# A change to a kernel

A Trainium2 kernel in raw Bass. Each change is traced through the code before it is run; then its result is given, and at the end why.

## The inputs

From the reference program:

~~~python
kernel_name = 'mk_conv_preact_d4_conv_nchw128_4a3cc7'
~~~

The reference program's inputs, by name, type and shape:

~~~text
x: float32 [8, 128, 64, 64]
L0_conv_conv_w: float32 [64, 64, 3, 3]
L0_conv_conv_b: float32 [64]
L0_conv_expand_w: float32 [64, 128]
L0_conv_concat_w: float32 [128, 64]
L0_conv_concat_b: float32 [64]
L0_conv_ln_g: float32 [64]
L0_conv_ln_b: float32 [64]
L0_conv_in_w: float32 [64, 256]
L0_conv_in_b: float32 [256]
L0_conv_conv1d_w: float32 [3, 128]
L0_conv_conv1d_b: float32 [128]
L0_conv_xproj_w: float32 [128, 36]
L0_conv_dt_w: float32 [4, 128]
L0_conv_dt_b: float32 [128]
L0_conv_A_log: float32 [128, 16]
L0_conv_D_ssm: float32 [128]
L0_conv_out_w: float32 [128, 64]
L0_conv_out_b: float32 [64]
L1_conv_w_down: float32 [128, 128, 9]
L1_conv_w_up: float32 [128, 128, 9]
L1_conv_w_right: float32 [128, 128, 9]
L1_conv_w_left: float32 [128, 128, 9]
L2_conv_w1: float32 [128, 128, 5, 1]
L2_conv_w3: float32 [128, 1, 3, 1]
L2_conv_w4: float32 [128, 3, 1, 8]
L3_conv_offset_w: float32 [27, 128, 3, 3]
L3_conv_offset_b: float32 [27]
L3_conv_dcn_w: float32 [128, 128, 3, 3]
L3_conv_dcn_b: float32 [128]
L3_conv_gamma: float32 [128]
L3_conv_beta: float32 [128]
~~~

## The kernel

This version passes the check below. Parts that the changes do not touch are left out, as marked.

~~~python
from contextlib import ExitStack
import concourse.bass as bass
import numpy as np
from concourse import mybir
F32 = mybir.dt.float32
F32R = mybir.dt.float32r
U32 = mybir.dt.uint32
ALU = mybir.AluOpType
ACT = mybir.ActivationFunctionType
AX_X = mybir.AxisListType.X
P = 128
B, H, W = 8, 64, 64
HW = H * W
CH = 512
# ... lines 15 to 20 left out
TAPS = 9
# ... lines 22 to 24 left out
def after(eng, sem, k, lag=0):
    eng.wait_ge(sem, k + (1 + CREDIT - lag))
def apart(eng, passed):
    eng.sem_inc(passed, 1)
def host_constants():
# ... lines 30 to 34 left out
    for half in (0, HALF):
        centre[:HALF, half:half + HALF] = np.eye(HALF) - 1.0 / HALF
# ... lines 37 to 47 left out
def group_norm_scales(nc, ctx_outer, G, summed=False):
    with ExitStack() as ctx:
# ... lines 50 to 58 left out
        with nc.Block() as block:
            @block.vector
            def _(dve):
                if summed:
                    for half in (4, 2, 1):
                        if half < 4:
                            dve.wait_ge(s_step, S + 3 - half)
                        x = G.sums[:].rearrange("p b a c -> p (b a) c")
                        nc.vector.tensor_tensor(x[:, :, 0:half], x[:, :, 0:half], x[:, :, half:2 * half], ALU.add).then_inc(s_step, 1)
# ... lines 68 to 90 left out
            def _(pe):
# ... lines 92 to 95 left out
            def _(act):
                act.wait_ge(s_step, S + B + 6)
                nc.scalar.activation(mv[:, :, 0], mean[:, 1, :], ACT.Sqrt, bias=G.eps5[:, 0:1]).then_inc(s_std, 1)
def layer1(nc, G, outer, x1_dram):
# ... lines 100 to 103 left out
    with ExitStack() as ctx:
        def sb(name, shape, dt=F32):
            return ctx.enter_context(nc.sbuf_tensor(name, shape, dt))
        def sem(name):
            return ctx.enter_context(nc.semaphore(name))
# ... lines 109 to 136 left out
        with nc.Block() as block:
            @block.sync
            def _(sp):
# ... lines 140 to 150 left out
            def _(pool):
# ... lines 152 to 164 left out
            def _(act):
# ... lines 166 to 212 left out
            def _(pe):
# ... lines 214 to 229 left out
            def _(dve):
# ... lines 231 to 262 left out
class Layer2Weights:
    def __init__(self, nc, G, outer, ctx):
        def sb(where, name, shape):
            return where.enter_context(nc.sbuf_tensor(name, shape, F32))
# ... lines 267 to 270 left out
        self.landed = ctx.enter_context(nc.semaphore("c_weights_landed"))
        self.made = ctx.enter_context(nc.semaphore("c_weights_made"))
    def load(self, sp):
        d = self.G.d
        sp.dma_start(self.w1[:], d["l2_w1"]).then_inc(self.landed, 16)
        sp.dma_start(self.w3[:].rearrange("p a o -> p (a o)"), d["l2_w3"].to_broadcast([P, K3 * P])).then_inc(self.landed, 16)
        sp.dma_start(self.w4g[:], d["l2_w4"]).then_inc(self.landed, 16)
    def make(self, pool):
        w7, edge, w4, w1, w3, tmp = self.G.w7, self.G.edge, self.G.w4, self.w1, self.w3, self.tmp
        pool.wait_ge(self.landed, 48)
# ... lines 281 to 301 left out
def load_images_and_weights(nc, G, T, x_dram, clear):
    with ExitStack() as ctx:
        def sb(name, shape, dt=F32):
            return ctx.enter_context(nc.sbuf_tensor(name, shape, dt))
# ... lines 306 to 316 left out
        s_zero, s_ld, s_mm, s_v, s_hw, s_st = [ctx.enter_context(nc.semaphore(f"w0_{n}"))
                                               for n in ("zero", "landed", "products", "made", "halves_landed", "stats")]
# ... lines 319 to 321 left out
        with nc.Block() as block:
            @block.gpsimd
            def _(pool):
# ... lines 325 to 334 left out
            def _(sp):
# ... lines 336 to 358 left out
            def _(pe):
# ... lines 360 to 370 left out
            def _(act):
# ... lines 372 to 374 left out
            def _(dve):
# ... lines 376 to 414 left out
        with nc.Block() as block:
            @block.sync
            def _(sp):
                for half in (0, HALF):
                    sp.dma_start(T.scale_hw[half:half + HALF, :], G.rstd[HALF:P, :]).then_inc(s_hw, 16)
                    sp.dma_start(T.shift_hw[half:half + HALF, :], G.shift[HALF:P, :]).then_inc(s_hw, 16)
                sp.wait_ge(s_hw, 64)
def layer0(nc, G, x_dram, x1_dram, c_dram):
# ... lines 423 to 427 left out
    with ExitStack() as ctx:
        def sb(name, shape, dt=F32):
            return ctx.enter_context(nc.sbuf_tensor(name, shape, dt))
# ... lines 431 to 476 left out
        def sem(name):
            q = ctx.enter_context(nc.semaphore("m_" + name))
            credited.append(q)
            return q
# ... lines 481 to 495 left out
        s.passed = ctx.enter_context(nc.semaphore("m_waits_passed"))
# ... lines 497 to 537 left out
        def front_act(g, b, c, what):
            act, par = nc.scalar, c % 2
            if what == "norm":
                act.wait_ge(s.xa[par], g * 16 + (32 - 16 * par))
                after(act, s.out, g, 4)
                apart(act, s.passed)
# ... lines 544 to 557 left out
            if what == "pad":
                act.wait_ge(s.xbl[par], g * 16 + (32 - 16 * par))
                after(act, s.out, g, 2)
                apart(act, s.passed)
# ... lines 562 to 647 left out
        def program(eng, at, chunk, front, finish, before=lambda: None):
# ... lines 649 to 670 left out
        with nc.Block() as block:
            @block.sync
            def _(sp):
                def x_centre(g, b, c):
                    after(sp, s.norm, g, 2)
                    apart(sp, s.passed)
# ... lines 677 to 681 left out
                def x_hw(g, b, c):
# ... lines 683 to 685 left out
                    apart(sp, s.passed)
# ... lines 687 to 695 left out
                def store(g, c):
                    after(sp, s.add, g)
                    apart(sp, s.passed)
                    sp.dma_start(x1_dram[:, bass.ds(g * CH, CH)], res[:, c % 2, :]).then_inc(s.stored, 16)
                def spread_C(g, c):
                    after(sp, s.c_out, g)
                    apart(sp, s.passed)
                    sp.dma_start(c_dram[c % 2].rearrange("o (n t) -> (o n) t", t=CH), c_out[:, c % 2, :]).then_inc(s.c_stored, 16)
                    sp.wait_ge(s.c_stored, 16 * g + (16 + CREDIT))
                    apart(sp, s.passed)
# ... lines 706 to 709 left out
                def reload(b):
                    apart(sp, s.passed)
                    sp.dma_start(G.X[:, bass.ds(b, 1), :].rearrange("p o f -> p (o f)"),
                                 x1_dram[:, bass.ds(b * HW, HW)]).then_inc(G.x_landed[b], 16)
                def image(b, first=False, reloading=False, last=False):
# ... lines 715 to 718 left out
                    for c in range(NCH):
# ... lines 720 to 722 left out
                        if c >= 2 or not first:
                            sp.wait_ge(s.stored, 16 * g - 16)
                            apart(sp, s.passed)
                            after(sp, s.squares, 2 * g - 3)
                            apart(sp, s.passed)
# ... lines 728 to 759 left out
            def _(pe):
# ... lines 761 to 785 left out
                def chunk(g, b, c, prev, parts_ahead):
                    tap = taps(g, c)
                    for n in range(NS):
# ... lines 789 to 798 left out
                        for _ in range(CONV_AT.get(n, 0)):
# ... lines 800 to 808 left out
            def _(act):
# ... lines 810 to 823 left out
                def statistics(g, b, c):
                    after(act, s.add, g)
                    apart(act, s.passed)
# ... lines 827 to 829 left out
                    apart(act, s.passed)
# ... lines 831 to 850 left out
            def _(pool):
# ... lines 852 to 870 left out
            def _(dve):
# ... lines 872 to 899 left out
def layers2_and_3(nc, G, x1_dram, x3_dram, out):
    E = W + 1
    NT = CH // P
    NG = TAPS * NT
    DEEP = 3
    BEHIND = 2
    RING, ring = DEEP * NT, G.ring
# ... lines 907 to 933 left out
    for i in range(NCH):
        at = T_AT + NT * i
# ... lines 936 to 943 left out
    ALL = NCH * TAPS
    NORM_STEPS = ((0, 5), (5, 9), (9, GN))
    ADD_AT = {T_AT - 1 + 5 * i: i for i in range(NCH)}
    X1_LOAD = {max(0, 5 * i - 6) // 2: i for i in range(1, NCH)}
    FIRST_NORM_AT = max(T_INDEX) + 1
    assert max(ADD_AT) < FIRST_NORM_AT and FIRST_NORM_AT + 2 < ALL
    with ExitStack() as ctx:
        def sb(name, shape, dt=F32):
            return ctx.enter_context(nc.sbuf_tensor(name, shape, dt))
        def sem(name):
            return ctx.enter_context(nc.semaphore(name))
        table = G.table
        base = sb("d_base", [P, 2, NCH, NG])
        off_w = sb("d_off_w", [P, TAPS + 1, QUAD])
        off_b = sb("d_off_b", [P, 1])
        dcn_w = sb("d_dcn_w", [P, TAPS, P])
        vecs = sb("d_vecs", [P, 3])
        w7, edge, w4 = G.w7, G.edge, G.w4
        s_const, s_zero, s_border = sem("d_constants"), sem("d_zeros"), sem("d_border_zeroed")
        with ExitStack() as ctx2:
            def sb2(name, shape, dt=F32):
                return ctx2.enter_context(nc.sbuf_tensor(name, shape, dt))
            def bank(name, shape):
                return ctx2.enter_context(nc.psum_tensor(name, shape, F32))
            xn2 = sb2("l2_xn", [P, 2, ROWS + 2 * PADH, WP])
            gate = sb2("l2_gate", [P, CH])
            zero = sb2("d_zero", [P, PADH * WP])
            st3 = sb2("d_stats", [P, NCH * 6])
            mv3 = sb2("d_mv", [P, 2])
            mom, gm = sb2("d_moments", [P, 2]), sb2("d_group_moments", [P, 2])
            t3 = sb2("d_gn_tmp", [P, 2])
            norms = sb2("d_norms", [P, 2, 2])
            x1 = gate
            xn = sb2("d_xn", [P, 2, (ROWS + 3) * E + 2])
            om_s = sb2("d_om", [P, CH])
            tT = sb2("d_tT", [P, 2, 4 * P])
            mask = sb2("d_mask", [P, NG])
            V, F, T1 = (sb2(f"d_{n}", [P, 2, NG]) for n in ("V", "F", "T1"))
            I = sb2("d_I", [P, 2, NG], mybir.dt.int32)
            WT = sb2("d_WT", [P, 2, 2, NG])
            J = sb2("d_J", [P, NG])
            tb = sb2("d_table_base", [P, 1])
            IDX = sb2("d_idx", [P, NCH, NG], U32)
            W4 = sb2("d_w4", [P, NCH, NG * 4])
            idx_now = sb2("d_idx_now", [P, 2, NG], U32)
            w_now = sb2("d_w_now", [P, 2, NG * 4])
            R = sb2("d_mix", [P, 3, NT, P])
            samp = sb2("d_samp", [P, 3, CH])
            ps_a = bank("l_ps_a", [P, CH])
            ps_b = bank("l_ps_b", [P, NT, P])
            ps_c = bank("l_ps_c", [P, CH])
            ps_om = ps_c[:, 0:NT * NO].rearrange("p (t o) -> p t o", o=NO)
            acc = bank("d_acc", [P, NT, P])
            ps_s = [bank(f"d_ps_s{i}", [P, NT, P]) for i in range(3)]
            ps_out = bank("d_ps_out", [P, CH])
            s_offs = sem("d_offsets_out")
            s_omT = sem("d_offsets_turned")
            s_tabT = sem("d_table_turned")
            s_tT = sem("d_table_tile_out")
            s_tab = [sem(f"d_table_stored{i}") for i in range(TILES)]
            s_math = sem("d_index_steps")
            s_mix, s_acc = sem("d_mixed"), sem("d_mix_steps")
            s_turn = sem("d_samples_turned")
            s_samp = sem("d_samples_out")
            s_dcn = sem("d_taps_summed")
            s_out = sem("d_output_kept")
            s_xn2, s_t4, s_gate = sem("c_xn_ready"), sem("c_gate_summed"), sem("c_gate_copied")
            s_t3, s_prod, s_x, s_st2 = sem("c_conv_done"), sem("c_product"), sem("c_x_updated"), sem("c_stats")
            s_add, s_st1 = sem("c_x1_added"), sem("c_x1_stats")
            s_gn, s_gm, s_sd = sem("d_gn_steps"), sem("d_gn_moments"), sem("d_gn_deviation")
            s_xn, s_conv, s_mask = sem("d_xn_ready"), sem("d_offsets_summed"), sem("d_mask")
            credited = (s_offs, s_omT, s_tabT, s_tT, s_math, s_mix, s_turn, s_samp, s_dcn, s_out, s_xn2, s_t4, s_gate,
                        s_t3, s_prod, s_x, s_st2, s_add, s_st1, s_gn, s_gm, s_sd, s_xn, s_conv, s_mask)
            s_x3 = sem("c_x3_stored")
            s_x1 = sem("c_x1_landed")
            def table_tile(s, m):
                if s.sampling or m % TILES < 2:
                    return tT[:, m % 2, :]
                return samp[:, m % 2, :]
            def table_bank(s, m):
                return ps_b if s.sampling or m % 2 == 0 else ps_s[0]
            s_wnow, s_inow, s_r0, s_st = sem("d_w_now"), sem("d_idx_now"), sem("d_corner0"), sem("d_stats")
            s_passed, s_passed_dve, s_passed_act = (sem(f"d_waits_passed{n}") for n in ("", "_dve", "_act"))
            s_land = [sem(f"d_tap_landed{i}") for i in range(DEEP)]
            s_tb = sem("d_table_base_set")
            XV = G.X[:].rearrange("p b (h w) -> p b h w", h=H)
            XF = G.X[:].rearrange("p b f -> p (b f)")
            SF = G.stats[:].rearrange("p b c s -> p (b c) s")
            SI = G.stats[:].rearrange("p b c s -> p b (c s)")
            class Pass:
                def __init__(self, p, sampling=True, preparing=True, first=False, adding=True):
                    self.p, self.sampling, self.preparing, self.first = p, sampling, preparing, first
                    self.adding = preparing and adding
                    self.q = p + 1
                def ahead(self, at, n):
                    if self.preparing and n in at:
                        return self.q, at[n]
                    if self.sampling and n + ALL in at:
                        return self.p, at[n + ALL]
                    return None
            def passes(eng, image, end=lambda: None):
                image(Pass(-1, sampling=False))
                image(Pass(0, first=True))
                with eng.Fori(1, B - 2) as p:
                    image(Pass(p))
                image(Pass(B - 2, adding=False))
                image(Pass(B - 1, preparing=False))
                end()
            with nc.Block() as block:
                @block.sync
                def _(sp):
                    def load_x1(q, i):
                        gA = NCH * q + i
                        after(sp, s_add, gA, 1)
                        apart(sp, s_passed)
                        sp.dma_start(x1[:], x1_dram[:, bass.ds(CH * gA, CH)]).then_inc(s_x1, 16)
                    for s in credited:
                        sp.sem_inc(s, CREDIT)
                    sp.sem_inc(s_add, NCH)
                    for dst, n in ((base[:].rearrange("p a c k -> p (a c k)"), "base"), (off_w[:], "off_w"),
                                   (off_b[:], "off_b"), (dcn_w[:], "dcn_w"), (vecs[:, 0:1], "dcn_b"),
                                   (vecs[:, 1:2], "gamma"), (vecs[:, 2:3], "beta")):
                        sp.dma_start(dst, G.d[n]).then_inc(s_const, 16)
                    sp.wait_ge(s_zero, 4)
                    sp.wait_ge(G.table_cleared, 16 * NCLEAR)
                    for a in range(2):
                        sp.dma_start(table[a, E * E:E * E + 1, :], xn[0:1, 0, 0:2 * P]).then_inc(s_border, 16)
                    sp.wait_ge(s_const, 16 * 7)
                    def image(s):
                        if not s.preparing:
                            return
                        q = s.q
                        after(sp, s_x, NCH * q + (NCH - 1))
                        apart(sp, s_passed)
                        sp.dma_start(x3_dram[q] if isinstance(q, int) else
                                     x3_dram[bass.ds(q, 1)].rearrange("o p f -> p (o f)"),
                                     G.X[:, q, :]).then_inc(s_x3, 16)
                        if s.adding:
                            load_x1(q + 1, 0)
                        flat = table[q % 2]
                        for m in range(ROUNDS):
                            if s.adding and m in X1_LOAD:
                                load_x1(q + 1, X1_LOAD[m])
                            after(sp, s_tT, ROUNDS * q + m)
                            apart(sp, s_passed)
                            if m < ROUNDS - 1:
                                sp.dma_start(flat[SPAN * m:SPAN * (m + 1), :].rearrange("(p s) e -> p (s e)", s=2),
                                             table_tile(s, m)).then_inc(s_tab[m % TILES], 16)
                            else:
                                sp.dma_start(flat[SPAN * m:E * E - 1, :], table_tile(s, m)[:, 0:2 * P]).then_inc(s_tab[m % TILES], 16)
                                sp.dma_start(flat[E * E - 1:E * E, :],
                                             table_tile(s, m)[P - 1:P, 2 * P:4 * P]).then_inc(s_tab[m % TILES], 16)
                    passes(sp, image)
                    for i in range(TILES):
                        sp.wait_ge(s_tab[i], 16 * IMAGE_STORES[i] * B)
                    sp.wait_ge(s_border, 32)
                    sp.wait_ge(s_x3, 16 * B)
                @block.gpsimd
                def _(pool):
                    pool.memset(xn2[:].rearrange("p a h w -> p (a h w)"), 0.0).then_inc(s_zero, 1)
                    pool.memset(zero[:], 0.0).then_inc(s_zero, 1)
                    pool.memset(xn[:].rearrange("p a f -> p (a f)"), 0.0).then_inc(s_zero, 1)
                    pool.memset(tb[:], 0.0).then_inc(s_zero, 1)
                    flat = table.rearrange("a r e -> (a r) e")
                    def image(s):
                        if not s.sampling:
                            return
                        if s.first:
                            pool.wait_ge(s_border, 32)
                            pool.wait_ge(G.table_cleared, 16 * NCLEAR)
                        for i in range(TILES):
                            pool.wait_ge(s_tab[i], 16 * IMAGE_STORES[i] * s.p + 16 * IMAGE_STORES[i])
                            apart(pool, s_passed)
                        for c in range(NCH):
                            gG = NCH * s.p + c
                            pool.wait_ge(s_inow, gG + 1)
                            apart(pool, s_passed)
# ... lines 1121 to 1126 stand in the diff
                                        in_offset=bass.IndirectOffsetOnAxis(ap=idx_now[:, c % 2, m:m + 1], axis=0),
                                    ).then_inc(s_land[k % DEEP], 16)
                    passes(pool, image)
                @block.scalar
                def _(act):
                    act.wait_ge(s_zero, 4)
                    def rows(dst, ready, p, c, above, below, side, scale, bias):
                        top, bottom = c == 0, c == NCH - 1
                        for r, k in ((0, above if top else 0), (above + ROWS, below if bottom else 0)):
                            if k:
                                act.activation(dst[:, r:r + k, :], zero[:, 0:k * dst.shape[2]].rearrange("p (h w) -> p h w", h=k),
                                               ACT.Copy)
                        lo = above if top else 0
                        n = above + ROWS + below - lo - (below if bottom else 0)
                        first = ROWS * c + lo - above
                        apart(act, s_passed_act)
                        act.activation(dst[:, lo:lo + n, side:side + W], XV[:, p, first:first + n, :],
                                       ACT.Identity, bias=bias, scale=scale).then_inc(ready, 1)
                    def keep_samples(gG, k):
                        after(act, s_turn, TAPS * gG + k)
                        after(act, s_dcn, TAPS * gG + k, 3)
                        act.activation(samp[:, k % 3, :], ps_s[k % 3][:].rearrange("p t c -> p (t c)"),
                                       ACT.Copy).then_inc(s_samp, 1)
                    def keep_output(gG):
                        act.wait_ge(s_dcn, TAPS * gG + (TAPS + CREDIT))
                        apart(act, s_passed_act)
                        act.activation(XF[:, bass.ds(CH * gG, CH)], ps_out[:], ACT.Identity,
                                       bias=vecs[:, 0:1]).then_inc(s_out, 1)
                    def sample(s, c, k):
                        gG = NCH * s.p + c
                        if k == 0:
                            act.wait_ge(s_wnow, gG + 1)
                            if c == 0:
                                act.wait_ge(s_x3, 16 * s.p + 16)
                        act.wait_ge(s_land[k % DEEP], 16 * NT * (TAPS // DEEP) * gG + 16 * NT * (k // DEEP + 1))
                        after(act, s_turn, TAPS * gG + k, 3)
                        for t in range(NT):
                            m = NT * k + t
                            r0 = act.activation(R[:, k % 3, t, :], ring[:, m % RING, 0:P], ACT.Copy,
                                                scale=w_now[:, c % 2, 4 * m:4 * m + 1])
                        r0.then_inc(s_r0, 1)
                        if k >= BEHIND:
                            keep_samples(gG, k - BEHIND)
                        elif not (s.first and c == 0):
                            keep_samples(gG - 1, k - BEHIND + TAPS)
                        if k == BEHIND and not (s.first and c == 0):
                            keep_output(gG - 1)
                    def deviation(q, which):
                        after(act, s_gn, GN * (2 * q + which) + 8)
                        act.activation(t3[:, 1:2], t3[:, 0:1], ACT.Sqrt, bias=G.eps5[:, 0:1]).then_inc(s_sd, 1)
                    def prepare(s, n):
                        if s.preparing:
                            q = s.q
                            if n in L_ROWS:
                                i = L_ROWS[n]
                                after(act, s_t3, NCH * q + i, 2)
                                if i == 0:
                                    after(act, s_gn, GN * 2 * q + (GN - 1))
                                rows(xn2[:, i % 2, :, :], s_xn2, q, i, PADH, PADH, PADW, norms[:, 0, 0:1], norms[:, 0, 1:2])
                            if n in L_GATE:
                                gL = NCH * q + L_GATE[n]
                                after(act, s_t4, gL)
                                after(act, s_x, gL, 1)
                                act.activation(gate[:], ps_b[:].rearrange("p t c -> p (t c)"), ACT.Copy).then_inc(s_gate, 1)
                            if n == NORM_AT + 2:
                                deviation(q, 1)
                            if s.adding and n == FIRST_NORM_AT + 2:
                                deviation(q + 1, 0)
                        if s.ahead(T_ROWS, n):
                            q, i = s.ahead(T_ROWS, n)
                            gT = NCH * q + i
                            if i == 0:
                                after(act, s_gn, GN * 2 * q + (2 * GN - 1))
                                if not s.sampling:
                                    act.wait_ge(s_const, 16 * 7)
                                    act.wait_ge(s_border, 32)
                            after(act, s_conv, gT, 2)
                            rows(xn[:, i % 2, 0:(ROWS + 3) * E].rearrange("p (h w) -> p h w", w=E), s_xn, q, i, 2, 1, 1,
                                 norms[:, 1, 0:1], norms[:, 1, 1:2])
                        if s.preparing and n in T_TILE:
                            q, m = s.q, T_TILE[n]
                            after(act, s_tabT, ROUNDS * q + m)
                            before = m - (2 if s.sampling else TILES)
                            if before >= 0:
                                act.wait_ge(s_tab[before % TILES], 16 * IMAGE_STORES[before % TILES] * q + 16 * (before // TILES + 1))
                            act.activation(table_tile(s, m), table_bank(s, m)[:].rearrange("p t c -> p (t c)"), ACT.Copy).then_inc(s_tT, 1)
                        if s.ahead(T_OFFS, n):
                            q, i = s.ahead(T_OFFS, n)
                            gT = NCH * q + i
                            after(act, s_conv, gT)
                            after(act, s_omT, gT, 1)
                            act.activation(om_s[:], ps_a[:], ACT.Identity, bias=off_b[:, 0:1]).then_inc(s_offs, 1)
                        if s.ahead(T_MASK, n):
                            q, i = s.ahead(T_MASK, n)
                            gT = NCH * q + i
                            after(act, s_omT, gT)
                            act.wait_ge(s_math, NM * gT + CREDIT)
                            act.activation(mask[:].rearrange("p (k t) -> p k t", t=NT),
                                           ps_om[:, :, 2 * TAPS:].rearrange("p t k -> p k t"),
                                           ACT.Sigmoid).then_inc(s_mask, 1)
                    def image(s):
                        for n in range(ALL):
                            if s.sampling:
                                sample(s, n // TAPS, n % TAPS)
                            prepare(s, n)
                    def end():
                        for k in range(TAPS - BEHIND, TAPS):
                            keep_samples(B * NCH - 1, k)
                        keep_output(B * NCH - 1)
                    deviation(0, 0)
                    passes(act, image, end=end)
                @block.tensor
                def _(pe):
                    def contract(gG, k):
                        pe.wait_ge(s_samp, TAPS * gG + (k + 1 + CREDIT))
                        if k == 0:
                            pe.wait_ge(s_out, gG + CREDIT)
                        pe.matmul(ps_out[:], dcn_w[:, k, :], samp[:, k % 3, :], start=(k == 0),
# ... lines 1245 to 1303 left out
                    def sample(s, c, k):
                        gG = NCH * s.p + c
                        pe.wait_ge(s_samp, TAPS * gG + (k - 3 + 1 + CREDIT))
                        after(pe, s_mix, TAPS * gG + k)
                        for t in range(NT):
                            turned = pe.transpose(ps_s[k % 3][:, t, :], R[:, k % 3, t, :], G.ident)
                        turned.then_inc(s_turn, 1)
                        if k >= BEHIND:
                            contract(gG, k - BEHIND)
                        elif not (s.first and c == 0):
                            contract(gG - 1, k - BEHIND + TAPS)
# ... lines 1315 to 1317 left out
                    def prepare(s, n):
# ... lines 1319 to 1336 left out
                        if s.ahead(T_TURN, n):
# ... lines 1338 to 1343 left out
                            for t in range(NT):
# ... lines 1345 to 1358 left out
                def _(dve):
                    def update(q, i):
# ... lines 1361 to 1367 left out
                        apart(dve, s_passed_dve)
# ... lines 1369 to 1371 left out
                        apart(dve, s_passed_dve)
                        dve.bn_stats(SF[:, gL, :], x).then_inc(s_st2, 1)
                    def add_x1(q, i):
                        gA = NCH * q + i
                        x = XF[:, bass.ds(CH * gA, CH)]
                        if not (isinstance(q, int) and q == 0):
                            dve.wait_ge(s_x1, 16 * gA + (16 - 16 * NCH))
                            apart(dve, s_passed_dve)
                            dve.tensor_tensor(x, x, x1[:], ALU.add).then_inc(s_add, 1)
                        after(dve, s_add, gA)
                        apart(dve, s_passed_dve)
                        dve.bn_stats(SF[:, gA, :], x).then_inc(s_st1, 1)
                    def image_norm(q, which, first, last):
                        step_0, norm = GN * (2 * q + which), norms[:, which, :]
                        def do(step, make, alone=False):
# ... lines 1387 to 1389 left out
                            if alone:
                                apart(dve, s_passed_dve)
# ... lines 1392 to 1409 left out
                    def next_table(s):
# ... lines 1411 to 1413 left out
                        apart(dve, s_passed_dve)
                    def indices(q, i, first, last):
# ... lines 1416 to 1423 left out
                        do(0, lambda: dve.tensor_tensor(V[:].rearrange("p a (k t) -> p a k t", t=NT),
                                                        ps_om[:, :, 0:2 * TAPS].rearrange("p t (k a) -> p a k t", a=2),
                                                        base[:, :, i, :].rearrange("p a (k t) -> p a k t", t=NT), ALU.add))
# ... lines 1427 to 1443 left out
                    def next_chunk(p, c):
                        gG = NCH * p + c
                        dve.wait_ge(s_math, NM * gG + (NM + CREDIT))
                        dve.tensor_copy(idx_now[:, c % 2, :], IDX[:, c, :]).then_inc(s_inow, 1)
                        dve.tensor_copy(w_now[:, c % 2, :], W4[:, c, :]).then_inc(s_wnow, 1)
                    def statistics(gG):
                        dve.wait_ge(s_out, gG + (1 + CREDIT))
                        apart(dve, s_passed_dve)
                        dve.bn_stats(SF[:, gG, :], XF[:, bass.ds(CH * gG, CH)]).then_inc(s_st, 1)
                    def sample(s, c, k):
                        gG = NCH * s.p + c
                        if k == 0:
                            dve.wait_ge(s_wnow, gG + 1)
                        after(dve, s_mix, TAPS * gG + k, 1)
                        dve.wait_ge(s_r0, TAPS * gG + (k + 1))
                        first = NT * (TAPS * c + k)
                        for corner in range(1, 4):
                            for t in range(NT):
                                m = NT * k + t
# ... lines 1463 to 1473 left out
                        if k == BEHIND + 2 and not (s.first and c == 0):
                            statistics(gG - 1)
# ... lines 1476 to 1521 left out
        with nc.Block() as block:
            @block.vector
            def _(dve):
# ... lines 1525 to 1542 left out
            def _(act):
# ... lines 1544 to 1553 left out
            def _(pool):
# ... lines 1555 to 1560 left out
            def _(sp):
# ... lines 1562 to 1566 left out
def build_program(nc, d, out):
# ... lines 1568 to 1573 left out
    with ExitStack() as ctx:
        def sb(name, shape, dt=F32):
            return ctx.enter_context(nc.sbuf_tensor(name, shape, dt))
# ... lines 1577 to 1653 left out
~~~

## The check

Each version is built for the chip and then run in the instruction-level simulator with its race detector on. The run must end, and the outputs must be finite and agree with the reference within bounds. A version can fail by a data race, a semaphore race, a deadlock, NaN or inf, wrong values, a read of memory that it has not written, or a refusal by the build. The simulator fills memory that was never written with NaN and refuses most reads of bytes that still belong to an earlier tile.

## Change 1, to the kernel above

~~~diff
--- before.py
+++ after.py
@@ -1121,6 +1121,9 @@
                             for k in range(TAPS):
                                 after(pool, s_mix, TAPS * gG + k, DEEP)
                                 apart(pool, s_passed)
+                                if k:
+                                    pool.wait_ge(s_land[(k - 1) % DEEP], 16 * NT * (TAPS // DEEP) * gG + 16 * NT * ((k - 1) // DEEP) + 16 * NT // 2)
+                                    apart(pool, s_passed)
                                 for m in range(NT * k, NT * k + NT):
                                     pool.indirect_dma_start(
                                         out=ring[:, m % RING, :], out_offset=None, in_=flat,
~~~

### Trace

1. There is one hunk, in the Pool `image` loop over `k`. For `k` from 1 to 8 it adds `pool.wait_ge(s_land[(k - 1) % DEEP], ...)` followed by `apart(pool, s_passed)`. It touches semaphores `s_land[0..2]` and `s_passed`. No buffer, bank, shape or index changes.

2. Constants: `NT = CH // P` is 512/128 = 4, `TAPS = 9`, `DEEP = 3`. The threshold is 192*gG + 64*((k-1)//3) + 32, because `16 * NT // 2` parses as 64 // 2 = 32. Each tap issues four `indirect_dma_start` calls, each `.then_inc(s_land[k % DEEP], 16)`, so a tap adds 64 to its semaphore and one chunk adds 192 to each of the three.

3. First trips, gG = 0. At k=1 the wait is `s_land[0]` >= 32; tap 0 will take it from 0 to 64. At k=2 it is `s_land[1]` >= 32, from 0 to 64. Middle, k=4: tap 3 on `s_land[0]`, threshold 96, range 64 to 128. Last, k=8: tap 7 on `s_land[1]`, threshold 160, range 128 to 192. For gG=1, k=1: threshold 224, range 192 to 256. Every threshold lies midway through the previous tap's four increments.

4. Can the wait hang? The four DMAs of tap k-1 were issued by Pool itself one trip earlier. They need nothing that comes after the wait: `after(pool, s_mix, TAPS * gG + k, DEEP)` had already passed for them. They land unaided and reach 64 past the base, above the threshold. ScalarE's wait, `16 * NT * (TAPS // DEEP) * gG + 16 * NT * (k // DEEP + 1)`, still asks only for issued taps. No cycle is formed.

5. Could an older tap's increments be mixed in? At tap k the existing wait is on `s_mix` for tap k-3. DVE's mixing waits on `s_r0`, which ScalarE raises after its wait for the full 64 of that tap on the same semaphore. So the base is settled before tap k issues, and only one tap's four DMAs are outstanding on any one `s_land` semaphore. Mixing across taps closes on that chain.

6. Within one tap, which increments meet the new wait? Take gG=0, k=1. Pool has issued DMAs m=0, 1, 2, 3 back to back, all raising `s_land[0]`, with no wait between them. The wait asks for 32 out of 64. Are m=0 and m=1 bound to be the ones that supply it? The Trainium skill's DMA page says that nothing orders DMAs across the 16 engines, that a later descriptor's completion does not show that an earlier write finished, and that two DMAs in flight should not share a semaphore whose intermediate value is waited for. So m=0 with m=2, or m=2 with m=3, or partial +1 counts from all four, can bring the value to 32. Different increments can meet this wait, and the remaining 32 may land before or after it. That question stays open in the code: no line orders the four.

7. How do the neighbouring waits differ? ScalarE's `act.wait_ge(s_land[k % DEEP], ...)` takes the full multiple of 64, at which all four have contributed and only one set of increments is possible. Likewise `s_const` is awaited at 16 * 7, after all seven loads, and `s_zero` at 4, after all four memsets. The new threshold is the one printed wait on these gathers that stops inside a group.

8. Does the added `apart` remove the ambiguity? `eng.sem_inc(passed, 1)` raises `s_passed` once the wait has gone by. It separates that wait from the following instruction and puts no order between the increments that preceded it.

9. Does memory order suffer? Ring slots for tap k are `m % RING`, RING = 12, reused after three taps and guarded by the unchanged `s_mix` wait. `idx_now[:, c % 2, :]` is guarded by the unchanged `s_inow` wait. Nothing reads gathered data on the strength of the new wait, so values and ring accesses keep their existing order. No new operand appears, and `wait_ge` with an expression in gG already occurs on this engine.

10. Weighing: deadlock, data race and wrong values close on steps 4, 5 and 9. What remains is step 6: from the very first chunk, at k=1, a wait for half of the completions of four unordered DMAs on one semaphore. It is met on every run of the loop and does not depend on unlucky data. The forecast is that the race detector reports a semaphore race at that wait. The doubt left is whether the detector treats DMAs of one queue as finishing in order.

Verdict before the run: it fails with a semaphore race (chance of passing: 14 in 100).

### Result

The version failed with a semaphore race.

~~~text
SemaphoreRace: Pool (I-10868) waits for semaphore $237 d_tap_landed0 >= 32, which can be met by Pool (I-10855) (incremented it to 16), Pool (I-10858) (incremented it to 32) and also by Pool (I-10861) (incremented it to 48), Pool (I-10864) (incremented it to 64): on hardware the wait may pass after either.
~~~

## Trying a fix

Step 6 found it: at gG=0, k=1, the wait for `d_tap_landed0` >= 32 can be met by the gathers listed at 16 and 32 or by those at 48 and 64. The threshold must cover all four, which is 64.

~~~diff
--- before.py
+++ after.py
@@ -1123,5 +1123,5 @@
                                 apart(pool, s_passed)
                                 if k:
-                                    pool.wait_ge(s_land[(k - 1) % DEEP], 16 * NT * (TAPS // DEEP) * gG + 16 * NT * ((k - 1) // DEEP) + 16 * NT // 2)
+                                    pool.wait_ge(s_land[(k - 1) % DEEP], 16 * NT * (TAPS // DEEP) * gG + 16 * NT * ((k - 1) // DEEP) + 16 * NT)
                                     apart(pool, s_passed)
                                 for m in range(NT * k, NT * k + NT):
~~~

Every threshold now equals ScalarE's for tap k-1, so all four gathers are needed. The next ones on that semaphore, of tap k+2, are issued by Pool after this wait. The four already issued land unaided, so no cycle forms. Within a chunk, Pool still paces each tap on the previous one, more strictly. The small doubt is a second fault hidden behind the first, such as in the extra `s_passed` increments. Chance of passing: 94 in 100.

The patched version passed the check.

The pass confirms that a threshold of all four gathers leaves no ambiguity; it does not show that half a tap had to be given up, and the patched version was not run on a chip. The patch cures the race but adds more order than needed: within a chunk, gathers of tap k can no longer be issued while the second half of tap k-1 is outstanding. The hidden second fault the forecast allowed for did not appear.

## Why change 1 failed

A wait for a partial count of the increments of outstanding DMAs is sound only if each increment that it does not count is ordered after the wait or after the increments that it counts. The message shows the rule, and the Trainium skill's DMA page gives the ground: nothing orders DMAs across the 16 engines, and two in flight on one semaphore can fill each other's count. Before the change, the only printed waits on `s_land` were ScalarE's, each for a tap's full count.

On a chip the wait could pass on other DMAs, but no printed line reads ring data on its strength: ScalarE still waited for the full 64. The ambiguity is real, yet by the printed code it only paces issue, so no harm is shown (not run).

The trace in hindsight. The deciding step is 6, and the thresholds in step 3 hold when recounted. Step 5 leaned partly on left-out DVE lines between the `s_r0` wait and the mixing; the message concerns the first such wait, before any older tap has raised `s_land[0]`, so it does not test that step. The doubt at the end of step 10, whether DMAs of one queue count as finishing in order, is settled: the checker does not treat these Pool gathers so. Even within one ring, a write after an earlier write is not ordered. The pass of the patched version fits steps 4 and 9, since it keeps a pacing wait on gathers already issued and the unchanged ring guards.

To carry over. When a wait is added on a semaphore that several outstanding DMAs raise, check that each increment that its threshold leaves out is ordered after the wait or after the increments that it counts. Where neither order exists, count all the outstanding increments, or give the DMAs that the wait means a semaphore of their own.
